# A one-column SBUF tile and a Pool memset into it ahead of each row gather of the relation layer

A Trainium2 kernel in raw Bass, reviewed for correctness before it was run.

## The reference

~~~python
import numpy as np
import jax
import jax.numpy as jnp
def _softmax(x, axis=-1):
    return jax.nn.softmax(x, axis=axis)
def _gelu(x):
    return jax.nn.gelu(x, approximate=True)
def _silu(x):
    return jax.nn.silu(x)
def _sigmoid(x):
    return jax.nn.sigmoid(x)
def _layernorm(x, axis=-1, eps=1e-05):
    m = jnp.mean(x, axis=axis, keepdims=True)
    v = jnp.var(x, axis=axis, keepdims=True)
    return (x - m) / jnp.sqrt(v + eps)
def _scatter_add(tgt, idx, src, axis=0):
    return tgt.at[idx].add(src)
def _segment_sum(src, seg, n):
    return jax.ops.segment_sum(src, seg, n)
kernel_name = 'mk_gnn_preln_d2_gnn_r16_192b42'
def setup_inputs(seed: int=0):
    np.random.seed(seed)
    _w = jnp.asarray
    def _rec_inputs():
        import jax
        import jax.numpy as jnp
        _gk = jax.random.key(seed)
        x = -0.0006008 + 1.001 * jax.random.normal(jax.random.fold_in(_gk, 1), (3125, 256), jnp.float32)
        src = jax.random.randint(jax.random.fold_in(_gk, 2), (100000,), 0, 3125, jnp.int32)
        dst = jnp.minimum((3125 * jax.random.uniform(jax.random.fold_in(_gk, 3), (100000,)) ** 2.0).astype(jnp.int32), 49999)
        _o = jnp.argsort(dst, stable=True)
        src = src[_o]
        dst = dst[_o]
        edge_attr_64 = 0.000312547 + 1.00004 * jax.random.normal(jax.random.fold_in(_gk, 12), (100000, 64), jnp.float32)
        edge_type_16 = jax.random.randint(jax.random.fold_in(_gk, 14), (100000,), 0, 16, jnp.int32)
        return (x, src, dst, edge_attr_64, edge_type_16)
    x, src, dst, edge_attr_64, edge_type_16 = _rec_inputs()
    def _L0_gnn_setup():
        import jax, jax.numpy as jnp
        import numpy as np
        N, E, H, DE = (625, 15625, 256, 64)
        EPS = 1e-05
        def _lin_init(k, fan_in, shape):
            s = 1.0 / np.sqrt(fan_in)
            return jax.random.uniform(k, shape, jnp.float32, -s, s)
        key = jax.random.key(seed)
        ks = jax.random.split(key, 12)
        x = jax.random.normal(ks[0], (N, H), jnp.float32)
        edge_index = jax.random.randint(ks[1], (2, E), 0, N)
        edge_attr = jax.random.normal(ks[2], (E, DE), jnp.float32)
        d_in = H + DE
        W1 = _lin_init(ks[3], d_in, (d_in, H))
        b1 = _lin_init(ks[4], d_in, (H,))
        W2 = _lin_init(ks[5], H, (H, H))
        b2 = _lin_init(ks[6], H, (H,))
        Wg = _lin_init(ks[7], d_in, (d_in, H))
        bg = _lin_init(ks[8], d_in, (H,))
        gamma = jnp.ones((H,), jnp.float32)
        beta = jnp.zeros((H,), jnp.float32)
        return {'x': x, 'edge_index': edge_index, 'edge_attr': edge_attr, 'W1': W1, 'b1': b1, 'W2': W2, 'b2': b2, 'Wg': Wg, 'bg': bg, 'gamma': gamma, 'beta': beta}
    _L0_gnn_all = _L0_gnn_setup()
    _L0_gnn_in = {k: v for k, v in _L0_gnn_all.items() if k in ('W1', 'b1', 'W2', 'b2', 'Wg', 'bg', 'gamma', 'beta')}
    del _L0_gnn_all
    def _L1_gnn_setup():
        import jax, jax.numpy as jnp
        import numpy as np
        from jax.ops import segment_sum
        N_NODES = 625
        N_EDGES = 10000
        IN_FEAT = 256
        OUT_FEAT = 256
        NUM_RELS = 16
        def _inv_degree(idx, n):
            deg = segment_sum(jnp.ones(idx.shape[0], dtype=jnp.float32), idx, num_segments=n)
            return jnp.where(deg > 0, 1.0 / deg, 0.0)
        def _typed_pass(feat, W, bias, src_idx, dst_idx, etypes, norm_per_edge, n):
            proj = jnp.einsum('ni,rio->rno', feat, W)
            m = proj[etypes, src_idx] + bias
            m = m * norm_per_edge[:, None]
            return segment_sum(m, dst_idx, num_segments=n)
        key = jax.random.key(seed)
        ks = jax.random.split(key, 8)
        feat = jax.random.normal(ks[0], (N_NODES, IN_FEAT), dtype=jnp.float32)
        Wf = jax.random.normal(ks[1], (NUM_RELS, IN_FEAT, OUT_FEAT), dtype=jnp.float32)
        Wb = jax.random.normal(ks[2], (NUM_RELS, IN_FEAT, OUT_FEAT), dtype=jnp.float32)
        loop_weight = jax.random.normal(ks[3], (IN_FEAT, OUT_FEAT), dtype=jnp.float32)
        forward_bias = jnp.zeros((OUT_FEAT,), dtype=jnp.float32)
        backward_bias = jnp.zeros((OUT_FEAT,), dtype=jnp.float32)
        self_bias = jnp.zeros((OUT_FEAT,), dtype=jnp.float32)
        src = jax.random.randint(ks[4], (N_EDGES,), 0, N_NODES, dtype=jnp.int32)
        dst = jax.random.randint(ks[5], (N_EDGES,), 0, N_NODES, dtype=jnp.int32)
        etypes = jax.random.randint(ks[6], (N_EDGES,), 0, NUM_RELS, dtype=jnp.int32)
        return {'feat': feat, 'Wf': Wf, 'Wb': Wb, 'loop_weight': loop_weight, 'forward_bias': forward_bias, 'backward_bias': backward_bias, 'self_bias': self_bias, 'src': src, 'dst': dst, 'etypes': etypes, 'use_dis_weight': 0, 'drop_out': 0}
    _L1_gnn_all = _L1_gnn_setup()
    _L1_gnn_in = {k: v for k, v in _L1_gnn_all.items() if k in ('Wf', 'Wb', 'loop_weight', 'forward_bias', 'backward_bias', 'self_bias')}
    del _L1_gnn_all
    return {'x': x, 'src': src, 'dst': dst, 'edge_attr_64': edge_attr_64, 'edge_type_16': edge_type_16, 'L0_gnn_W1': _L0_gnn_in['W1'], 'L0_gnn_b1': _L0_gnn_in['b1'], 'L0_gnn_W2': _L0_gnn_in['W2'], 'L0_gnn_b2': _L0_gnn_in['b2'], 'L0_gnn_Wg': _L0_gnn_in['Wg'], 'L0_gnn_bg': _L0_gnn_in['bg'], 'L0_gnn_gamma': _L0_gnn_in['gamma'], 'L0_gnn_beta': _L0_gnn_in['beta'], 'L1_gnn_Wf': _L1_gnn_in['Wf'], 'L1_gnn_Wb': _L1_gnn_in['Wb'], 'L1_gnn_loop_weight': _L1_gnn_in['loop_weight'], 'L1_gnn_forward_bias': _L1_gnn_in['forward_bias'], 'L1_gnn_backward_bias': _L1_gnn_in['backward_bias'], 'L1_gnn_self_bias': _L1_gnn_in['self_bias']}
def reference(x, src, dst, edge_attr_64, edge_type_16, L0_gnn_W1, L0_gnn_b1, L0_gnn_W2, L0_gnn_b2, L0_gnn_Wg, L0_gnn_bg, L0_gnn_gamma, L0_gnn_beta, L1_gnn_Wf, L1_gnn_Wb, L1_gnn_loop_weight, L1_gnn_forward_bias, L1_gnn_backward_bias, L1_gnn_self_bias):
    import jax
    import jax.numpy as jnp
    def _L0_gnn_ref(x, edge_index, edge_attr, W1, b1, W2, b2, Wg, bg, gamma, beta):
        import jax, jax.numpy as jnp
        import numpy as np
        N, E, H, DE = (625, 15625, 256, 64)
        EPS = 1e-05
        def _lin_init(k, fan_in, shape):
            s = 1.0 / np.sqrt(fan_in)
            return jax.random.uniform(k, shape, jnp.float32, -s, s)
        src, dst = (edge_index[0], edge_index[1])
        ei = jnp.concatenate([x[src], edge_attr], axis=-1)
        core = jnp.maximum(ei @ W1 + b1, 0.0) @ W2 + b2
        gate = jax.nn.sigmoid(ei @ Wg + bg)
        msg = gate * core
        agg = jax.ops.segment_sum(msg, dst, num_segments=x.shape[0])
        out = agg + x
        mu = jnp.mean(out, axis=-1, keepdims=True)
        var = jnp.var(out, axis=-1, keepdims=True)
        out = (out - mu) * jax.lax.rsqrt(var + EPS) * gamma + beta
        return out
    def _L1_gnn_ref(feat, Wf, Wb, loop_weight, forward_bias, backward_bias, self_bias, src, dst, etypes, use_dis_weight, drop_out):
        import jax, jax.numpy as jnp
        import numpy as np
        from jax.ops import segment_sum
        N_NODES = 625
        N_EDGES = 10000
        IN_FEAT = 256
        OUT_FEAT = 256
        NUM_RELS = 16
        def _inv_degree(idx, n):
            deg = segment_sum(jnp.ones(idx.shape[0], dtype=jnp.float32), idx, num_segments=n)
            return jnp.where(deg > 0, 1.0 / deg, 0.0)
        def _typed_pass(feat, W, bias, src_idx, dst_idx, etypes, norm_per_edge, n):
            proj = jnp.einsum('ni,rio->rno', feat, W)
            m = proj[etypes, src_idx] + bias
            m = m * norm_per_edge[:, None]
            return segment_sum(m, dst_idx, num_segments=n)
        n = feat.shape[0]
        norm_f = _inv_degree(dst, n)[dst]
        m_forward = _typed_pass(feat, Wf, forward_bias, src, dst, etypes, norm_f, n)
        norm_b = _inv_degree(src, n)[src]
        m_backward = _typed_pass(feat, Wb, backward_bias, dst, src, etypes, norm_b, n)
        s = feat @ loop_weight
        s = s + s + self_bias
        return s + m_forward + m_backward
    edge_index = jnp.stack([src, dst])
    h = jnp.maximum(_layernorm(x, axis=-1), 0.0)
    x = x + _L0_gnn_ref(h, edge_index, edge_attr_64, L0_gnn_W1, L0_gnn_b1, L0_gnn_W2, L0_gnn_b2, L0_gnn_Wg, L0_gnn_bg, L0_gnn_gamma, L0_gnn_beta)
    h = jnp.maximum(_layernorm(x, axis=-1), 0.0)
    x = x + _L1_gnn_ref(h, L1_gnn_Wf, L1_gnn_Wb, L1_gnn_loop_weight, L1_gnn_forward_bias, L1_gnn_backward_bias, L1_gnn_self_bias, src, dst, edge_type_16, 0, 0)
    return x
_drawn_inputs = setup_inputs
def setup_inputs(seed=0):
    import zlib
    import numpy as np
    out = dict(_drawn_inputs(seed))
    spreads = {'L0_gnn_gamma': (1.0, 0.2),
     'L0_gnn_beta': (0.0, 0.1),
     'L1_gnn_forward_bias': (0.0, 0.8),
     'L1_gnn_backward_bias': (0.0, 0.8),
     'L1_gnn_self_bias': (0.0, 0.8)}
    factors = {'L0_gnn_bg': 6.03}
    for name, (base, spread) in spreads.items():
        noise = np.random.default_rng([zlib.crc32(name.encode()), seed]).standard_normal(out[name].shape)
        drawn = base * np.exp(spread * noise) if base else spread * noise
        out[name] = jnp.asarray(drawn.astype(out[name].dtype))
    for name, factor in factors.items():
        out[name] = (out[name] * factor).astype(out[name].dtype)
    return out
~~~

## The kernel before

This version passed the check below.

Parts that the change does not touch are left out, as marked.

~~~python
import concourse.bass as bass
from concourse import mybir
from contextlib import ExitStack
F32 = mybir.dt.float32
F32R = mybir.dt.float32r
I32 = mybir.dt.int32
ALU = mybir.AluOpType
ACT = mybir.ActivationFunctionType
AX = mybir.AxisListType
RMAX = bass.bass_isa.ReduceOp.max
P = 128
NODES, H, DE, RELS = 3125, 256, 64, 16
EDGES = 100000
NB = -(-NODES // P)
NPAD = NB * P
LAST = NODES - (NB - 1) * P
J = 4
SE = J * P
ST = -(-EDGES // SE)
COLS = ST * J
HK = H // P
AW = H + 2
NQ = RELS
EPS = 1e-5
NW = 12
XA = 10
GB = 5
TS = 4
OB = 6
SI = COLS // 8
S1 = 12
T1 = 2 * SI + NQ // 2 + 1
S2 = SI // 4 + 1
T2 = T1 + 2 * SI + 4
RG = 4
RI = P // RG
RR = COLS // RG
RP = ST // RG
GS = 4
QS = 24
RS = 12
HS = 6
RF = 8
assert ST == GS + QS * NQ // 2 and QS % GS == 0 and QS == NB - 1
assert ST % 2 == 0 and NQ % 2 == 0 and NB % 5 == 0 and (NB - 1) % OB == 0
assert ST % GS == 0 and COLS % RG == 0 and ST % RG == 0 and SI == S1 * (NQ // 2) + 2 == 2 * (S2 + QS)
assert (ST - GS) % RS == 0 and (ST - GS) % (2 * RF) == 0 and 2 * QS % RF == 0
def gnn_program(nc, x, dst_l, src_l, typ_l, ea_t, W1, b1, W2, b2, Wg, bg, gamma, beta,
                Wrel, Wl, fbias, bbias, sbias, out):
    ptab = nc.dram_tensor("ptab", (NPAD, 2 * H), F32, kind="Internal").ap()
    proj = [nc.dram_tensor(f"proj{d}", (RELS * NPAD, H), F32, kind="Internal").ap() for d in range(2)]
    sorted1 = nc.dram_tensor("sorted1", (P, COLS), F32, kind="Internal").ap()
    sorted2 = nc.dram_tensor("sorted2", (P, COLS), F32, kind="Internal").ap()
    ctx = ExitStack()
    with ctx:
        def sb(name, shape, dt=F32):
            return ctx.enter_context(nc.sbuf_tensor(name, shape, dt))
        def pb(name, shape):
            return ctx.enter_context(nc.psum_tensor(name, shape, F32))
        def sem(name):
            return ctx.enter_context(nc.semaphore(name))
        res = sb("res", [P, NB, H])
        acc = sb("acc", [P, NB, AW])
        stats = sb("stats", [P, NB, 6])
        mv = sb("mv", [P, NB, 2])
        rstd = sb("rstd", [P, NB])
        nmr = sb("nmr", [P, NB])
        inv = sb("inv", [P, NB])
        eps_t = sb("eps_t", [P, 1])
        ones_c = sb("ones_c", [P, 1])
        ws = sb("ws", [P, 2, 2, 2 * H], F32R)
        w2s = ws[:, 0, :, :].rearrange("p c (k f) -> p c k f", k=HK)
        wbs = ws[:, 1, :, :]
        bias_k = sb("bias_k", [P, 2, H], F32R)
        ones_k = sb("ones_k", [P, P], F32R)
        some = sb("some", [P, NB])
        rows_a = sb("rows_a", [P, 4 * H])
        brow, gamma_b, beta_b = rows_a[:, 0:2 * H], rows_a[:, 2 * H:3 * H], rows_a[:, 3 * H:4 * H]
        rows_b = sb("rows_b", [P, 4 * H])
        fbias_b, sbias_b = rows_b[:, 0:H], rows_b[:, H:2 * H]
        ident = sb("ident", [P, P])
        iota = sb("iota", [P, P])
        base = sb("base", [P, NB])
        dst_f = sb("dst_f", [P, COLS])
        src_f = sb("src_f", [P, COLS])
        row_src = sb("row_src", [P, COLS], I32)
        src_t = sb("src_t", [P, COLS], I32)
        key = sb("key", [P, COLS])
        srt = sb("srt", [P, COLS])
        row_dst = sb("row_dst", [P, COLS], I32)
        tops = sb("tops", [P, 8 * S2])
        win = [sb(f"win{k}", [1, ST], I32) for k in range(2)]
        slot = sb("slot", [P, GS, J], I32)
        onehot = sb("onehot", [P, 3, J, P])
        fa = sb("fa", [P, 10240])
        pbuf = fa[:, 0:4096].rearrange("p (a j f) -> p a j f", a=2, j=J)
        gate = fa[:, 4096:6144].rearrange("p (a j f) -> p a j f", a=2, j=J)
        ea = fa[:, 8192:8192 + SE].rearrange("p (a e) -> p a e", a=2)
        dst_i, typ_i = (fa[:, n * COLS:(n + 1) * COLS].bitcast(I32) for n in range(2))
        wbraw = fa[:, 2400:2912]
        tstage = fa[:, 4096:4096 + TS * 512].rearrange("p (a f) -> p a f", a=TS)
        scr = [fa[:, 1568:1568 + COLS], fa[:, 3072:3072 + COLS]]
        w2raw = fa[:, 7232:7744]
        wtop = fa[:, 9216:10240].rearrange("p (k f) -> p k f", k=HK)
        bias_raw = fa[0:2, 6144:6144 + 2 * H].rearrange("p (d f) -> p d f", d=2)
        bias_raw2 = fa[DE:DE + 2, 6144:6144 + H].rearrange("p (d f) -> p d f", d=1)
        gbuf = [t.rearrange("p (j f) -> p j f", j=J) for t in
                [fa[:, n * J * H:(n + 1) * J * H] for n in range(GS)]
                + [rows_a[:, :], ws[:, 1, :, :].bitcast(F32).rearrange("p c f -> p (c f)"), rows_b[:, :],
                   ws[:, 0, :, :].bitcast(F32).rearrange("p c f -> p (c f)")]]
        pstage = [fa[:, 4224 + n * 512:4736 + n * 512].rearrange("p (r f) -> p r f", r=2) for n in range(5)]
        wlraw = fa[:, 7232:7744]
        src_blk = fa[:, 7232:7232 + COLS]
        wraw = fa[:, 8192:10240].rearrange("p (a k r f) -> p a k r f", a=2, k=HK, r=2)
        wred = fa[:, 6800:6800 + 2 * ST].rearrange("p (a s) -> p a s", a=2)
        ohf = onehot[:, :, :, :].rearrange("p a j n -> p a (j n)")
        wex = [t.rearrange("p (a s) -> p a s", a=2) for t in (ohf[0:1, 1, 0:2 * ST], fa[0:1, 7624:7624 + 2 * ST])]
        wall = [t.rearrange("p (a s) -> p a s", a=2) for t in (ohf[:, 2, 0:2 * ST], fa[:, 7232:7232 + 2 * ST])]
        hr = sb("hr", [P, 16896], F32R)
        uT = hr[:, 0:4096].rearrange("p (a c h k e) -> p a c h k e", a=2, c=2, h=2, k=HK)
        eas = hr[:, 4096:5120].rearrange("p (a c e) -> p a c e", a=2, c=2)
        HALVES = (slice(0, DE), slice(DE, 2 * DE))
        msg_all = hr[:, 5120:5120 + 4 * J * AW].rearrange("p (a c j f) -> p a c j f", a=2, c=2, j=J)
        msg_counts = hr[:, 5120:5120 + 4 * J * AW].bitcast(F32).rearrange("p (a c j f) -> p a c j f", a=2, c=2, j=J)[:, :, 0, :, H:AW]
        msg = msg_all[:, :, :, :, 0:H]
        onehot0 = hr[:, 9248:9248 + 3 * SE].rearrange("p (a j n) -> p a j n", a=3, j=J)
        hT = hr[:, 0:12800].rearrange("p (c k n) -> p c k n", c=2, k=HK)
        wsp = hr[:, 12800:16896].rearrange("p (a c k f) -> p a c k f", a=2, c=2, k=HK)
        wtops = hr[:, 12800:14848].rearrange("p (c k f) -> p c k f", c=2, k=HK)
        hTt = hr[:, 14848:15872].rearrange("p (a c k n) -> p a c k n", a=2, c=2, k=HK)
        slot_iota, slot_base = srt[:, 0:P].bitcast(I32), srt[:, P:P + NB].bitcast(I32)
        raw2 = hr[:, 0:RS * J * AW].bitcast(F32).rearrange("p (a j f) -> p a j f", a=RS, j=J)
        onehot2 = [fa[:, c:c + 2 * SE].rearrange("p (j n) -> p j n", j=J) for c in (8192, 9216, 4224, 5248, 2064, 3096)]
        further_onehot = fa[:, 6272:6272 + SE].rearrange("p (j n) -> p j n", j=J)
        PARTS = ((1, 0), (0, 1), (0, 0))
        pu = pb("pu", [P, HK, SE])
        pg = pb("pg", [P, J, H])
        pc = pb("pc", [P, J, H])
        pa = pb("pa", [P, 2, SE])
        pslots = [pu[:, 0, :], pu[:, 1, :], pg[:, 0:2, :].rearrange("p j f -> p (j f)"),
                  pg[:, 2:4, :].rearrange("p j f -> p (j f)"), pc[:, 0:2, :].rearrange("p j f -> p (j f)")]
        pair_sums = [pu[:, :, :], pg[:, :, :].rearrange("p (a j) f -> p a (j f)", a=2), pa[:, :, :]]
        further_sums = pc[:, 0:2, :].rearrange("p j f -> p (j f)")
        iota_p, fbias_p = pc[:, 2, :], pc[:, 3, :]
        s_memset = sem("s_memset")
        s_x = [sem(f"s_xin{k}") for k in range(2)]
        s_wt = sem("s_wt")
        s_wthi = sem("s_wthi")
        s_wtlo = sem("s_wtlo")
        s_thi = sem("s_thi")
        s_xlast = sem("s_xlast")
        s_idx = sem("s_idx")
        s_w = sem("s_w")
        s_xzero = sem("s_xzero")
        s_dve = sem("s_dve")
        s_pool = sem("s_pool")
        s_go = sem("s_go")
        s_var = [sem(f"s_var{k}") for k in range(3)]
        s_std = [sem(f"s_std{k}") for k in range(3)]
        s_norm = [sem(f"s_norm{k}") for k in range(3)]
        s_x1 = sem("s_x1")
        s_w2 = sem("s_w2")
        s_split = sem("s_split")
        s_eah = sem("s_eah")
        s_eal = sem("s_eal")
        s_ulo = sem("s_ulo")
        s_hhi = sem("s_hhi")
        s_whi = sem("s_whi")
        s_wlo = sem("s_wlo")
        s_h = [sem(f"s_h{k}") for k in range(3)]
        s_tr = [sem(f"s_tr{k}") for k in range(2)]
        s_hT = [sem(f"s_hT{k}") for k in range(2)]
        s_tab = sem("s_tab")
        s_tabc = sem("s_tabc")
        s_tabst = [sem(f"s_tabst{k}") for k in range(TS)]
        s_wmm = [sem(f"s_wmm{k}") for k in range(2)]
        s_wall = [sem(f"s_wall{k}") for k in range(2)]
        s_win = [sem(f"s_win{k}") for k in range(2)]
        s_ready = sem("s_ready")
        s_sort = sem("s_sort")
        s_step = sem("s_step")
        s_out1 = sem("s_out1")
        s_in1 = sem("s_in1")
        s_out2 = sem("s_out2")
        s_plan = sem("s_plan")
        s_gath = [[sem(f"s_gath{k}_{h}") for h in range((2, RF, RS)[k])] for k in range(3)]
        s_back = sem("s_back")
        s_ea = [sem(f"s_ea{k}") for k in range(2)]
        s_u = sem("s_u")
        s_relu = sem("s_relu")
        s_g = sem("s_g")
        s_gsum = sem("s_gsum")
        s_gate = sem("s_gate")
        s_core = sem("s_core")
        s_msg = sem("s_msg")
        s_mhi = sem("s_mhi")
        s_mlo = sem("s_mlo")
        s_oh = [sem(f"s_oh{k}") for k in range(3)]
        s_agg = [sem(f"s_agg{k}") for k in range(3)]
        s_add = [sem(f"s_add{k}") for k in range(3)]
        s_xoh = [sem(f"s_xoh{k}") for k in range(3)]
        s_xadd = [sem(f"s_xadd{k}") for k in range(3)]
        s_ones = sem("s_ones")
        s_xagg = [sem(f"s_xagg{k}") for k in range(3)]
        s_self = sem("s_self")
        s_sb = sem("s_sb")
        s_selfadd = sem("s_selfadd")
        s_zero = [sem(f"s_zero{k}") for k in range(2)]
        s_wrel = [sem(f"s_wrel{k}") for k in range(2)]
        s_proj = sem("s_proj")
        s_pev = [sem(f"s_pev{k}") for k in range(5)]
        s_pst = [sem(f"s_pst{k}") for k in range(5)]
        s_g1 = [sem(f"s_g1_{k}") for k in range(2)]
        s_mean = sem("s_mean")
        s_final = sem("s_final")
        s_out = sem("s_out")
        block = ctx.enter_context(nc.Block())
        def past(s, n):
            return not isinstance(s, int) or s >= n
        def group(g):
            return range(GB * g, GB * (g + 1))
        def turned(k, b):
            bank = (pa[:, 0, 0:H], pa[:, 1, 0:H], pc[:, 2, :])[b % (3 if k else 2)]
            return bank.rearrange("p (k n) -> p k n", k=HK)
        def evacuate(eng, copy, q, b):
            n = b % 5
            eng.wait_ge(s_proj, NB * q + b + 1)
            if b >= 5:
                eng.wait_ge(s_pst[n], 16 * (5 * q + b // 5))
            elif past(q, 1):
                eng.wait_ge(s_pst[n], 16 * 5 * q)
            copy(pstage[n].rearrange("p r f -> p (r f)"), pslots[n]).then_inc(s_pev[n], 1)
        def supertiles(eng):
            yield 0, 0, 0
            yield 1, 1, 0
            with eng.Fori(0, ST // 2 - 1) as i:
                yield 2 * i + 2, 0, i + 1
                yield 2 * i + 3, 1, i + 1
        def windows_of(eng, k, s, n):
            _, words = nc.values_load_multi_w_load_instructions(
                win[k][0:1, bass.ds(s, n)], engines=(eng.engine,), min_val=0, max_val=(1 << 24) - 1,
                skip_runtime_bounds_check_because="the program packs them")
            return [(bounded(eng, w & 31), bounded(eng, (w >> 5) & 31), (w >> 10) & 0x3FFF) for w in words]
        def bounded(eng, v):
            return eng.snap(nc.s_assert_within(v, 0, NB - 1, skip_runtime_bounds_check_because="they are blocks' numbers"))
        def quads(eng):
            for n in range(GS):
                yield n, n, 0
            with eng.Fori(1, ST // GS) as i:
                for n in range(GS):
                    yield GS * i + n, n, i
        @block.sync
        def _(sp):
            for c, (b0, b1_) in enumerate(((0, XA), (XA, NB - 1))):
                sp.dma_start(res[:, b0:b1_, :], x[b0 * P:b1_ * P, :].rearrange("(b p) f -> p b f", p=P)).then_inc(s_x[c], 16)
            sp.wait_ge(s_xzero, 1)
            sp.dma_start(res[0:LAST, NB - 1, :], x[(NB - 1) * P:NODES, :]).then_inc(s_xlast, 16)
            for t, a in ((gamma_b, gamma), (beta_b, beta), (sbias_b, sbias), (fbias_b, fbias)):
                sp.dma_start(t[:, :], a.to_broadcast([P, H])).then_inc(s_w, 16)
            for b in range(NB):
                sp.wait_ge(s_tabc, b + 1)
                sp.dma_start(ptab[b * P:(b + 1) * P, :], tstage[:, b % TS, :]).then_inc(s_tabst[b % TS], 16)
            sp.wait_ge(s_tab, NB)
            sp.wait_ge(s_ready, 1)
            for s, par, pair in supertiles(sp):
                if past(s, 2):
                    sp.wait_ge(s_eal, s - 1)
                sp.dma_start(ea[:, par, :], ea_t[bass.ds(s, 1), :, :].rearrange("o d e -> (o d) e")).then_inc(s_ea[par], 16)
            wv = Wrel.rearrange("(q r) (k p) f -> q p k r f", r=2, p=P)
            pv = [proj[d].rearrange("(q r b p) f -> q p b r f", r=2, b=NB, p=P) for d in range(2)]
            def load_weights(q, par):
                for kk in range(HK):
                    sp.dma_start(wraw[:, par, kk, :, :],
                                 wv[bass.ds(q, 1), :, kk, :, :].rearrange("q p r f -> (q p) r f")).then_inc(s_wrel[par], 16)
            def store_projections(q, d):
                for b in range(NB):
                    n = b % 5
                    sp.wait_ge(s_pev[n], 5 * q + b // 5 + 1)
                    sp.dma_start(pv[d][bass.ds(q - d * (NQ // 2), 1), :, b, :, :].rearrange("q p r f -> (q p) r f"),
                                 pstage[n]).then_inc(s_pst[n], 16)
            def relations(i, d, last=False):
                for u in range(2):
                    q = 2 * i + u
                    store_projections(q, d)
                    if not last:
                        sp.wait_ge(s_wlo, q + 1)
                        load_weights(q + 2, u)
            sp.wait_ge(s_core, ST)
            load_weights(0, 0)
            load_weights(1, 1)
            sp.wait_ge(s_add[0], ST)
            sp.dma_start(wlraw.rearrange("p (k f) -> p k f", k=HK), Wl.rearrange("(k p) f -> p k f", p=P)).then_inc(s_w2, 16)
            with sp.Fori(0, NQ // 4) as i:
                relations(i, 0)
            sp.wait_ge(s_sort, T1)
            sp.dma_start(sorted1, srt[:, :]).then_inc(s_out1, 16)
            sp.wait_ge(s_out1, 16)
            for g in range(RG):
                sp.dma_start(key[g * RI:(g + 1) * RI, :].rearrange("i (k r) -> i k r", r=RR),
                             sorted1.rearrange("(k i) (g r) -> g i k r", i=RI, r=RR)[g]).then_inc(s_in1, 16)
            with sp.Fori(NQ // 4, NQ // 4 + 2) as i:
                relations(i, 1)
            sp.wait_ge(s_sort, T2)
            sp.dma_start(sorted2, srt[:, :]).then_inc(s_out2, 16)
            sp.wait_ge(s_out2, 16)
            for g in range(RG):
                for q in range(P // RI):
                    sp.dma_start(key[q * RI:(q + 1) * RI, g * J * RP:(g + 1) * J * RP].rearrange("i (s j) -> i s j", j=J),
                                 sorted2.rearrange("(g i) (s q j) -> g q i s j", i=RI, q=P // RI, j=J)[g, q]).then_inc(s_back, 16)
            with sp.Fori(NQ // 4 + 2, NQ // 2 - 1) as i:
                relations(i, 1)
            relations(NQ // 2 - 1, 1, last=True)
            for n in range(5):
                sp.wait_ge(s_pst[n], 16 * 5 * NQ)
            for b in range(0, NB - 1, OB):
                sp.wait_ge(s_final, b + OB)
                sp.dma_start(out[b * P:(b + OB) * P, :].rearrange("(b p) f -> p b f", p=P), res[:, b:b + OB, :]).then_inc(s_out, 16)
            sp.wait_ge(s_final, NB)
            sp.dma_start(out[(NB - 1) * P:NODES, :], res[0:LAST, NB - 1, :]).then_inc(s_out, 16)
            sp.wait_ge(s_out, 16 * ((NB - 1) // OB + 1))
        @block.gpsimd
        def _(pool):
            nc.gpsimd.iota(slot_iota, pattern=[[1, P]], base=0, channel_multiplier=0)
            nc.gpsimd.iota(slot_base, pattern=[[P, NB]], base=0, channel_multiplier=0)
            nc.gpsimd.memset(ident[:, :], 0.0).then_inc(s_pool, 1)
            pool.wait_ge(s_pool, 1)
            nc.gpsimd.affine_select(out=ident[:, :], in_=ident[:, :], compare_op=ALU.not_equal, fill=1.0,
                                    base=0, pattern=[[-1, P]], channel_multiplier=1).then_inc(s_memset, 1)
            def reduce_windows(k):
                pool.wait_ge(s_wmm[k], 1)
                nc.gpsimd.partition_all_reduce(wall[k].rearrange("p a s -> p (a s)"),
                                               wred.rearrange("p a s -> p (a s)"), P, RMAX).then_inc(s_wall[k], 1)
            for k in range(3):
                for c, more in ((s_xoh[k], 0), (s_xagg[k], 0), (s_xadd[k], 1)):
                    pool.sem_inc(c, NB + more)
            reduce_windows(0)
            for k in range(TS):
                pool.wait_ge(s_tabst[k], 16 * -(-(NB - k) // TS))
            pool.wait_ge(s_idx, 48)
            nc.gpsimd.tensor_copy(slot[:, 0:2, :].rearrange("p a j -> p (a j)"), src_t[:, 0:2 * J]).then_inc(s_plan, 1)
            pool.wait_ge(s_ready, 1)
            def gather_nodes(s, n):
                if past(s, 2):
                    pool.wait_ge(s_u, s - 1)
                    pool.wait_ge(s_gsum, s - 1)
                pool.wait_ge(s_plan, s if past(s, 2) else 1)
                pool.sem_inc(s_go, 1)
                for j in range(J):
                    if j == J // 2 and past(s, 3):
                        pool.wait_ge(s_msg, s - 2)
                        pool.sem_inc(s_go, 1)
                    pool.indirect_dma_start(pbuf[:, n % 2, j, :], None, ptab[:, :],
                                            bass.IndirectOffsetOnAxis(ap=slot[:, n, j:j + 1], axis=0)
                                            ).then_inc(s_gath[0][n % 2], 16)
                    if not isinstance(s, int) or s + 2 < ST:
                        of = s + 2 if isinstance(s, int) else pool.snap(nc.s_assert_within(s + 2, 0, ST - 1, skip_runtime_bounds_check_because="the last are left out"))
                        last = nc.gpsimd.tensor_copy(slot[:, (n + 2) % GS, j:j + 1], src_t[:, bass.ds(J * of + j, 1)])
                        if j == J - 1:
                            last.then_inc(s_plan, 1)
            for n in range(GS):
                gather_nodes(n, n)
            with pool.Fori(1, ST // GS - 1) as i:
                for n in range(GS):
                    gather_nodes(GS * i + n, n)
            for n in range(GS):
                gather_nodes(ST - GS + n, n)
            pool.wait_ge(s_zero[0], 1)
            def gather_rows(buffer, table, rows, s, landed):
                for j in range(J):
                    pool.indirect_dma_start(buffer[:, j, 0:H], None, table,
                                            bass.IndirectOffsetOnAxis(ap=rows[:, J * s + j:J * s + j + 1], axis=0)
                                            ).then_inc(landed, 16)
            for n in range(5):
                pool.wait_ge(s_pst[n], 16 * 5 * (NQ // 2))
            pool.wait_ge(s_sb, 1)
            for s in range(ST):
                if s >= RF:
                    pool.wait_ge(s_agg[1], s - RF + 2)
                if s == RF - 1:
                    pool.wait_ge(s_self, NB)
                gather_rows(gbuf[s % RF], proj[0][:, :], row_src, s, s_gath[1][s % RF])
            reduce_windows(1)
            for n in range(5):
                pool.wait_ge(s_pst[n], 16 * 5 * NQ)
            for s in range(ST):
                if s >= RS:
                    pool.wait_ge(s_agg[2], s - RS + 2)
                gather_rows(raw2[:, s % RS, :, :], proj[1][:, :], row_dst, s, s_gath[2][s % RS])
        @block.scalar
        def _(act):
            def sqrt_var(k, g, b0, b1_):
                act.wait_ge(s_var[k], g + 1)
                nc.scalar.activation(rstd[:, b0:b1_], mv[:, b0:b1_, 1], ACT.Sqrt, bias=eps_t[:, 0:1]).then_inc(s_std[k], 1)
            def normalise(k, b, src, func):
                if k == 0 and b in (0, XA):
                    act.wait_ge(s_norm[k], 1 + b // XA)
                elif k == 2 and b % GB == 0:
                    act.wait_ge(s_norm[k], b // GB + 1)
                nc.scalar.activation(acc[:, b, 0:H], src[:, b, 0:H], func, bias=nmr[:, b:b + 1],
                                     scale=rstd[:, b:b + 1]).then_inc(s_h[k], 1)
            for n, w in enumerate((W1, Wg)):
                act.dma_start(wtop[:, :, n * H:(n + 1) * H], w[0:H, :].rearrange("(k p) f -> p k f", p=P)).then_inc(s_wt, 16)
            for n, b in enumerate((b1, bg)):
                act.dma_start(brow[:, n * H:(n + 1) * H], b.to_broadcast([P, H])).then_inc(s_wt, 16)
            for t, a in ((dst_i, dst_l), (src_t, src_l), (typ_i, typ_l)):
                act.dma_start(t[:, :], a).then_inc(s_idx, 16)
            for n, w in enumerate((W1, Wg)):
                for h in range(2):
                    act.dma_start(wbraw[h * DE:(h + 1) * DE, n * H:(n + 1) * H], w[H:H + DE, :]).then_inc(s_w, 16)
            act.dma_start(w2raw.rearrange("p (k f) -> p k f", k=HK), W2.rearrange("(k p) f -> p k f", p=P)).then_inc(s_w, 16)
            for d, bias in enumerate((b2, bbias)):
                act.dma_start(bias_raw[:, d, :], bias.to_broadcast([2, H])).then_inc(s_w, 16)
            act.dma_start(bias_raw2[:, 0, :], b2.to_broadcast([2, H])).then_inc(s_w, 16)
            def table_high(b):
                act.wait_ge(s_tr[0], b + 1)
                if b >= 2:
                    act.wait_ge(s_tab, b - 1)
                nc.scalar.copy(hTt[:, b % 2, 0, :, :], pa[:, b % 2, 0:H].rearrange("p (k n) -> p k n", k=HK)).then_inc(s_thi, 1)
            act.wait_ge(s_wt, 64)
            nc.scalar.copy(wtops[:, 0, :, :], wtop).then_inc(s_wthi, 1)
            sqrt_var(0, 0, 0, XA)
            normalise(0, 0, res, ACT.Relu)
            normalise(0, 1, res, ACT.Relu)
            for b in range(NB):
                if b == 6:
                    sqrt_var(0, 1, XA, NB)
                if b + 2 < NB:
                    normalise(0, b + 2, res, ACT.Relu)
                table_high(b)
            def features_high(s, par, pair):
                act.wait_ge(s_ea[par], 16 * (pair + 1))
                if past(s, 2):
                    act.wait_ge(s_u, s - 1)
                    act.wait_ge(s_g, s - 1)
                nc.scalar.copy(eas[:, par, 0, :], ea[:, par, :]).then_inc(s_eah, 1)
            def relu_high(s, par):
                act.wait_ge(s_u, s + 1)
                if past(s, 2):
                    act.wait_ge(s_core, s - 1)
                for h in range(2):
                    last = nc.scalar.activation(uT[:, par, 0, h, :, :].rearrange("p k e -> p (k e)"), pu[:, h, :], ACT.Relu)
                last.then_inc(s_relu, 1)
            def gates(s, par):
                act.wait_ge(s_gsum, s + 1)
                nc.scalar.activation(gate[:, par, :, :], gate[:, par, :, :], ACT.Sigmoid).then_inc(s_gate, 1)
            def messages_high(s, par):
                act.wait_ge(s_msg, s + 1)
                if past(s, 2):
                    act.wait_ge(s_add[0], s - 1)
                nc.scalar.copy(msg[:, par, 0, :, :], gate[:, par, :, :]).then_inc(s_mhi, 1)
            def l0_quad(r, first=False, last=False):
                for u in range(GS):
                    if not (last and u == GS - 1):
                        features_high(GS * r + u + 1, 1 - u % 2, 2 * r + (u + 1) // 2)
                    relu_high(GS * r + u, u % 2)
                    gates(GS * r + u, u % 2)
                    if u or not first:
                        messages_high(GS * r + u - 1, 1 - u % 2)
            act.wait_ge(s_idx, 48)
            features_high(0, 0, 0)
            l0_quad(0, first=True)
            with act.Fori(1, ST // GS - 1) as r:
                l0_quad(r)
            l0_quad(ST // GS - 1, last=True)
            messages_high(ST - 1, 1)
            def transposed_high(b):
                act.wait_ge(s_tr[1], b + 1)
                nc.scalar.copy(hT[:, 0, :, b * P:(b + 1) * P], turned(1, b)).then_inc(s_hhi, 1)
            def relations(i, next_i):
                for u in range(2):
                    if next_i is True or u == 0:
                        weights_high(2 * i + u + 1, 1 - u, i + u)
                    for b in range(NB):
                        evacuate(act, nc.scalar.copy, 2 * i + u, b)
            def weights_high(q, par, half):
                act.wait_ge(s_wrel[par], 16 * HK * (half + 1))
                if past(q, 2):
                    act.wait_ge(s_proj, NB * (q - 1))
                nc.scalar.copy(wsp[:, par, 0, :, :].rearrange("p k f -> p (k f)"),
                               wraw[:, par, :, :, :].rearrange("p k r f -> p (k r f)")).then_inc(s_whi, 1)
            def node_group(g):
                if g < NB // GB:
                    sqrt_var(1, g, GB * g, GB * (g + 1))
                if g == 0:
                    weights_high(0, 0, 0)
                for n in range(GB + 1):
                    if 1 <= g <= NB // GB and n < GB:
                        normalise(2, group(g - 1)[n], res, ACT.Relu)
                    if g >= 2 and n >= 1:
                        evacuate(act, nc.scalar.copy, 0, group(g - 2)[n - 1])
                    if 1 <= g <= NB // GB and n >= 1:
                        transposed_high(group(g - 1)[n - 1])
                if g < NB // GB:
                    sqrt_var(2, g, GB * g, GB * (g + 1))
                elif g == NB // GB:
                    weights_high(1, 1, 0)
            for g in range(NB // GB + 2):
                node_group(g)
            weights_high(2, 0, 1)
            for b in range(NB):
                evacuate(act, nc.scalar.copy, 1, b)
            with act.Fori(1, NQ // 4) as i:
                relations(i, True)
            with act.Fori(NQ // 4, NQ // 2 - 1) as i:
                relations(i, True)
            relations(NQ // 2 - 1, False)
            for b in range(NB):
                act.wait_ge(s_mean, b + 1)
                nc.scalar.copy(acc[:, b, :], iota[:, 0:1].to_broadcast([P, AW])).then_inc(s_zero[1], 1)
        @block.tensor
        def _(pe):
            def transposes(k, b):
                pe.wait_ge(s_h[2 * k], b + 1)
                buffers = 3 if k else 2
                if b >= buffers:
                    pe.wait_ge(s_hT[k], b - buffers + 1)
                for kk in range(HK):
                    last = nc.tensor.transpose(turned(k, b)[:, kk, :], acc[:, b, kk * P:(kk + 1) * P], ident[:, :])
                last.then_inc(s_tr[k], 1)
            def table(b):
                pe.wait_ge(s_hT[0], b + 1)
                if b >= 2:
                    pe.wait_ge(s_tabc, b - 1)
                for n, (a, c) in enumerate(PARTS):
                    for kk in range(HK):
                        last = nc.tensor.matmul(pu[:, b % 2, :], hTt[:, b % 2, a, kk, :], wtops[:, c, kk, :],
                                                start=(n == kk == 0), stop=(n == 2 and kk == HK - 1))
                last.then_inc(s_tab, 1)
            def own(b):
                if b >= 2:
                    pe.wait_ge(s_selfadd, b - 1)
                for n, (a, c) in enumerate(PARTS):
                    for kk in range(HK):
                        last = nc.tensor.matmul(pa[:, b % 2, 0:H], hT[:, a, kk, b * P:(b + 1) * P], w2s[:, c, kk, :],
                                                start=(n == kk == 0), stop=(n == 2 and kk == HK - 1))
                last.then_inc(s_self, 1)
            pe.wait_ge(s_memset, 1)
            transposes(0, 0)
            pe.wait_ge(s_wtlo, 1)
            for b in range(NB):
                if b + 1 < NB:
                    transposes(0, b + 1)
                table(b)
            pe.wait_ge(s_tabc, NB)
            pe.wait_ge(s_ready, 1)
            def core_bias(s):
                if past(s, 1):
                    pe.wait_ge(s_msg, s)
                for h, half in enumerate(HALVES):
                    nc.tensor.matmul(pc[:, 2 * h:2 * h + 2, :], ones_k[half, :], bias_k[half, 0:1, :].to_broadcast([DE, 2, H]),
                                     start=True, stop=False)
            def edge_products(s, par, pair):
                pe.wait_ge(s_eal, s + 1)
                if past(s, 1):
                    pe.wait_ge(s_gsum, s)
                for jj in range(2):
                    for n, (a, c) in enumerate(PARTS):
                        for h, half in enumerate(HALVES):
                            last = nc.tensor.matmul(pg[:, 2 * h + jj, :], eas[half, par, a, jj * P:(jj + 1) * P],
                                                    wbs[half, c, H:2 * H], start=(jj == n == 0), stop=(jj == 1 and n == 2))
                last.then_inc(s_g, 1)
                if past(s, 1):
                    pe.wait_ge(s_ulo, s)
                for kk in range(HK):
                    for n, (a, c) in enumerate(PARTS):
                        for h, half in enumerate(HALVES):
                            nc.tensor.matmul(pu[:, h, kk * SE // 2:(kk + 1) * SE // 2], wbs[half, c, kk * P:(kk + 1) * P],
                                             eas[half, par, a, :], start=(kk == n == 0), stop=False)
                if past(s, 2):
                    core_bias(s - 1)
# ... lines 571 to 1171 left out
_INS = ['x', 'dst_l', 'src_l', 'typ_l', 'ea_t', 'W1', 'b1', 'W2', 'b2', 'Wg', 'bg', 'gamma', 'beta',
        'Wrel', 'Wl', 'fbias', 'bbias', 'sbias']
def kernel(**inputs):
# ... lines 1175 to 1197 left out
    for name in _INS:
        a = np.ascontiguousarray(named[name])
        arrays["in_" + name] = a
        args.append(nc.dram_tensor("in_" + name, a.shape, mybir.dt.from_np(a.dtype), kind="ExternalInput").ap())
    args.append(nc.dram_tensor("out_0", (NODES, H), F32, kind="ExternalOutput").ap())
# ... lines 1203 to 1206 left out
~~~

## The change

The relation layer fetches projected rows with one indirect DMA per 128 edges, all issued by the Pool engine through `gather_rows`. This version puts a very small Pool instruction, a memset of a spare `[P, 1]` tile, in front of every one of those gathers. The Pool stream in both relation passes then alternates compute and DMA, as `gather_nodes` already does with its slot copies. The tile carries no data, so the results are meant to stay the same.

~~~diff
--- before.py
+++ after.py
@@ -67,8 +67,9 @@
         nmr = sb("nmr", [P, NB])
         inv = sb("inv", [P, NB])
         eps_t = sb("eps_t", [P, 1])
         ones_c = sb("ones_c", [P, 1])
+        spare = sb("spare", [P, 1])
         ws = sb("ws", [P, 2, 2, 2 * H], F32R)
         w2s = ws[:, 0, :, :].rearrange("p c (k f) -> p c k f", k=HK)
         wbs = ws[:, 1, :, :]
         bias_k = sb("bias_k", [P, 2, H], F32R)
@@ -366,8 +367,9 @@
                 gather_nodes(ST - GS + n, n)
             pool.wait_ge(s_zero[0], 1)
             def gather_rows(buffer, table, rows, s, landed):
                 for j in range(J):
+                    nc.gpsimd.memset(spare[:, 0:1], 0.0)
                     pool.indirect_dma_start(buffer[:, j, 0:H], None, table,
                                             bass.IndirectOffsetOnAxis(ap=rows[:, J * s + j:J * s + j + 1], axis=0)
                                             ).then_inc(landed, 16)
             for n in range(5):
~~~

## The check

The check is the build for the chip, then a run in the instruction-level simulator with its race detector on. The run must end, and the outputs must be finite and agree with the reference within bounds. The ways it can end:

A. it passes
B. a data race: two accesses to the same memory (SBUF, PSUM or DRAM) that nothing orders, a PSUM bank conflict among them
C. a semaphore race: a wait that different increments can meet, or an increment or clear that is not ordered with a wait and can change what the wait sees
D. deadlock or hang: instructions wait on each other for ever, whether the build finds the cycle, the simulator stops, or the run times out
E. NaN or inf turns up in an output or on the way
F. wrong values: finite, but they differ from the reference by more than the check allows
G. a read of memory that was never written or still holds another tile's data, or an access out of bounds
H. the build refuses the kernel: no space, an operand or instruction that the hardware rules do not allow, or a check of the builder such as low-precision accumulation
I. the chip stops the program with an error

## The review, before the run

The edit adds one allocation and one instruction inside `gather_rows`. That function runs `ST` = 196 times per pass, with `J` = 4 gathers each, over two passes. This makes 1568 memsets, all in unrolled Python loops.

**Ordering on `spare` (least trusted).** The only accesses are `nc.gpsimd.memset(spare[:, 0:1], 0.0)`, repeated. Nobody reads the tile, so no read-after-write or write-after-read exists. What remains is write-after-write on one engine, with no increment on the memsets and no wait between consecutive memsets in a trip.
- The kernel does order a same-engine dependence elsewhere: `memset(ident[:, :], 0.0).then_inc(s_pool, 1)` is followed by `pool.wait_ge(s_pool, 1)`. There, however, `affine_select` reads what the memset wrote.
- The Trainium skill's GPSIMD reference says the eight cores are not ordered against each other by consecutive Pool instructions. It also says core k serves partitions 16k to 16k+15 of each instruction. Two memsets of the same column therefore have each byte written by the same core in program order.
- The start of the Pool block already relies on in-order completion. The two `iota` writes carry no increment of their own and are published through a later instruction.
- A detector that demands a semaphore even for same-engine write-after-write would report this at the second gather. That is the main way to fail.

**SBUF space.** Summing the visible allocations per partition:
- `hr` 67584, `fa` 40960, `acc` 25800, `res` 25600.
- Seven `COLS` arrays at 3136 each, 21952 together.
- `ws` 8192, `rows_a` plus `rows_b` 8192, `onehot` 6144, `bias_k` 2048.
- The remaining small tensors bring the total to 211748 bytes.

Padding each tensor to 32 bytes gives about 212032, and `spare` raises that to 212064. The Trainium skill's SBUF page gives 224 KiB less 16 KiB of DMA scratch, which is 212992. About 950 bytes stay free, apart from any constants the builder allocates. It is tight but it fits.

**Shifted addresses.** `spare` sits before `ws`, so later tensors move by 4 or 32 bytes. All of them hold 4-byte elements and stay element-aligned. The aliases (`gbuf`, `raw2`, `onehot2`) are views of their parent tensors and move with them. Safe.

**Gather destinations.** `pool.wait_ge(s_agg[1], s - RF + 2)` and `pool.wait_ge(s_agg[2], s - RS + 2)` still precede the whole `gather_rows` call. If such a wait ends up carried by the memset, the Pool stream is in order and the DMA behind it is still held. The `s == RF - 1` wait on `s_self` also stays ahead of the first use of `ws[:, 0]` as a buffer. Safe.

**Semaphore counts.** The memset increments nothing. Each supertile still adds 4 × 16 = 64 to its own `s_gath[k][lane]`, so every consumer's target is unchanged. Safe.

**Deadlock.** The memset waits on nothing new. The SBUF port shared with VectorE is held only for the length of an instruction, so contention costs time and cannot form a cycle. The extra 1568 instructions are too few to threaten the run time. Safe.

**Legality.** It is a 128-partition, one-element fp32 SBUF memset on Pool with no PSUM operand. Pool compute between indirect DMAs is already proven by the `tensor_copy` inside `gather_nodes`. Safe.

**Uninitialised reads and numerics.** `spare` is never read. The index columns `row_src` and `row_dst`, the tables and the destinations are untouched, so the values should be identical to those of the version that passed.

The remaining doubt is how strictly same-engine rewrites are judged. Same-engine ordering is normally needed for a read of fresh data, and none occurs here.

Chances: A 73%, B 17%, C 1%, D 2%, E 0.5%, F 1%, G 1%, H 4%, I 0.5%.

Forecast: A.

## The result

The version failed with a data race.

~~~text
RaceCondition: Single-core race (core 0)
WRITE(spare) without proper synchronization with prior op WRITE(spare) which is Pool instruction #1573, but this WRITE is only synchronized with Pool instructions through #1564.
Prior Instruction I-1528 :  PL Memset wait:S[s_sb]>=1 out=[dt.float32@spare_set:[[1, 128], [1, 1]]] mode=Const constant=0 
Current Instruction I-1532 :  PL Memset out=[dt.float32@spare_set:[[1, 128], [1, 1]]] mode=Const constant=0 
~~~

## The repair

A later version passed the same check. Against the failing version:

~~~diff
--- before.py
+++ after.py
@@ -62,19 +62,19 @@
         res = sb("res", [P, NB, H])
         acc = sb("acc", [P, NB, AW])
         stats = sb("stats", [P, NB, 6])
         mv = sb("mv", [P, NB, 2])
         rstd = sb("rstd", [P, NB])
         nmr = sb("nmr", [P, NB])
         inv = sb("inv", [P, NB])
         eps_t = sb("eps_t", [P, 1])
         ones_c = sb("ones_c", [P, 1])
-        spare = sb("spare", [P, 1])
+        spare = sb("spare", [P, COLS], mybir.dt.uint8)
         ws = sb("ws", [P, 2, 2, 2 * H], F32R)
         w2s = ws[:, 0, :, :].rearrange("p c (k f) -> p c k f", k=HK)
         wbs = ws[:, 1, :, :]
         bias_k = sb("bias_k", [P, 2, H], F32R)
         ones_k = sb("ones_k", [P, P], F32R)
         some = sb("some", [P, NB])
         rows_a = sb("rows_a", [P, 4 * H])
         brow, gamma_b, beta_b = rows_a[:, 0:2 * H], rows_a[:, 2 * H:3 * H], rows_a[:, 3 * H:4 * H]
         rows_b = sb("rows_b", [P, 4 * H])
@@ -149,18 +149,19 @@
         s_wthi = sem("s_wthi")
         s_wtlo = sem("s_wtlo")
         s_thi = sem("s_thi")
         s_xlast = sem("s_xlast")
         s_idx = sem("s_idx")
         s_w = sem("s_w")
         s_xzero = sem("s_xzero")
         s_dve = sem("s_dve")
         s_pool = sem("s_pool")
+        s_spare = sem("s_spare")
         s_go = sem("s_go")
         s_var = [sem(f"s_var{k}") for k in range(3)]
         s_std = [sem(f"s_std{k}") for k in range(3)]
         s_norm = [sem(f"s_norm{k}") for k in range(3)]
         s_x1 = sem("s_x1")
         s_w2 = sem("s_w2")
         s_split = sem("s_split")
         s_eah = sem("s_eah")
         s_eal = sem("s_eal")
@@ -362,32 +363,33 @@
                 gather_nodes(n, n)
             with pool.Fori(1, ST // GS - 1) as i:
                 for n in range(GS):
                     gather_nodes(GS * i + n, n)
             for n in range(GS):
                 gather_nodes(ST - GS + n, n)
             pool.wait_ge(s_zero[0], 1)
             def gather_rows(buffer, table, rows, s, landed):
                 for j in range(J):
-                    nc.gpsimd.memset(spare[:, 0:1], 0.0)
+                    nc.gpsimd.memset(spare[:, J * s + j:J * s + j + 1], 0).then_inc(s_spare, 1)
                     pool.indirect_dma_start(buffer[:, j, 0:H], None, table,
                                             bass.IndirectOffsetOnAxis(ap=rows[:, J * s + j:J * s + j + 1], axis=0)
                                             ).then_inc(landed, 16)
             for n in range(5):
                 pool.wait_ge(s_pst[n], 16 * 5 * (NQ // 2))
             pool.wait_ge(s_sb, 1)
             for s in range(ST):
                 if s >= RF:
                     pool.wait_ge(s_agg[1], s - RF + 2)
                 if s == RF - 1:
                     pool.wait_ge(s_self, NB)
                 gather_rows(gbuf[s % RF], proj[0][:, :], row_src, s, s_gath[1][s % RF])
             reduce_windows(1)
+            pool.wait_ge(s_spare, COLS)
             for n in range(5):
                 pool.wait_ge(s_pst[n], 16 * 5 * NQ)
             for s in range(ST):
                 if s >= RS:
                     pool.wait_ge(s_agg[2], s - RS + 2)
                 gather_rows(raw2[:, s % RS, :, :], proj[1][:, :], row_dst, s, s_gath[2][s % RS])
         @block.scalar
         def _(act):
             def sqrt_var(k, g, b0, b1_):
~~~

## Which parts matter

Each of these was run through the same check:

- only the part of the repair at lines 71 to 71 (from `spare = sb("spare", [P, 1])`) of the failing version: failed with a data race, as before
- only the part of the repair at lines 158 to 158 (from `s_go = sem("s_go")`) of the failing version: failed with a data race, as before
- the repair without its part at lines 71 to 71 (from `spare = sb("spare", [P, 1])`) of the failing version: was refused by the build ("IndexError: slice (Some(1), Some(2), None) for dimension 1 is out of range [0, 1] for [128, 1] /   line 1207, in kernel: gnn_program(nc, *args) /   line 323, in gnn_program: @block.gpsimd")
- the repair without its part at lines 371 to 371 (from `nc.gpsimd.memset(spare[:, 0:1], 0.0)`) of the failing version: failed with a data race, as before
- the repair without its part at lines 385 to 385 (from `for n in range(5):`) of the failing version: failed with a data race, as before

## Why

**The fault.** The line `nc.gpsimd.memset(spare[:, 0:1], 0.0)` writes the same column every time it runs. With `ST` = 196 and `J` = 4, that is 784 writes per pass and 1568 over the two passes. None carries an increment, so no wait can name a memset's completion directly.

Inside `gather_rows` there is no wait at all. The waits in the first pass sit in the caller: `if s >= RF:` and `if s == RF - 1:`, with `RF` = 8. At `s` = 0 neither applies, so the Pool block meets no wait between the memsets for `j` = 0 and `j` = 1. The indirect DMA between them increments `landed`, and Pool does not wait on that there.

**How the message comes about.** The prior instruction carries `wait:S[s_sb]>=1`. The statement `pool.wait_ge(s_sb, 1)` stands directly before the first pass, so this is the memset of `s` = 0, `j` = 0. The current one carries no wait, and the next write of `spare` in code order is `s` = 0, `j` = 1.

The tool numbers the first memset Pool instruction #1573. It finds the second synchronised with Pool only through #1564, which is earlier. The detector does not take program order on Pool as ordering two writes of one byte. It wants a completion that has been waited for, and it reports the first pair it meets.

**What the repair does.** It has four places that act together.

- `spare` becomes `[P, COLS]` and the memset writes `spare[:, J * s + j:J * s + j + 1]`. Within one pass `J * s + j` runs from 0 to 783 with no repeat, so no two memsets of a pass overlap. That removes the reported pair.
- The second pass uses the same 784 columns again. Each memset now adds 1 to `s_spare`, and `pool.wait_ge(s_spare, COLS)` stands between the passes. The first pass adds exactly 784. The second pass's increments come after the wait on the same engine, so they cannot help to meet it.

**What the runs of parts show.**

- Widening the tile alone still raced, because the memset still wrote column 0.
- The part with the new semaphore alone still raced, since nothing incremented it or waited on it.
- The repair with the old memset line still raced: that line rewrites column 0 and increments nothing, so in that run the wait on `s_spare` could never be met.
- The repair without the wait between the passes also raced. By the code, the only overlap left there is the second pass on the first. The `s_wmm`, `s_pst` and `s_agg` waits around it therefore did not order the two passes for the detector.
- Without the wider tile the build refused the index for column 1. That only shows that the two lines belong together.

The first pass is cured by having no overlap. The second is cured by a true completion wait. Neither hides an access from the check.

**What is not settled.** The new column and the increment are in one part, so they were not run apart. By the code, the increment only serves the later wait. The change to `uint8` was not tested by itself. It keeps the tile at 784 bytes per partition, where fp32 would take 3136, and the review estimated about 950 bytes free. A wait on `s_spare` after every memset into the one-column tile should also order the writes (not run). No message was printed for the runs of parts that raced, and the printed lines do not show what #1564 is.

## On a chip

Harm on a chip looks unlikely: every memset writes the same zero and no printed line reads `spare`, so any order leaves the same bytes. The Trainium skill's GPSIMD Engine Reference adds that each core serves its own 16 partitions, and that the measured stale case is a read of partitions which another core wrote. No chip run is shown, so this rests on the code and that page.

## The review in hindsight

The review named the cause and chose another letter. It marked ordering on `spare` as least trusted and said that a strict detector "would report this at the second gather", which is where the report came. It then gave B 17% and forecast A.

The step that went wrong is "Same-engine ordering is normally needed for a read of fresh data, and none occurs here." This was an assumption about the detector, and no line of code closed it. The fact that each byte is written "by the same core in program order" bears on the chip, not on what the detector accepts.

The supporting precedent was weak. The two `iota` writes go to `srt[:, 0:P]` and `srt[:, P:P + NB]`, which do not overlap, so they say nothing about rewriting one address.

The `ident` example was read only halfway. `affine_select` has `out=ident[:, :]` as well as `in_=ident[:, :]`, so its wait on `s_pool` covers a rewrite too. In `gather_nodes` the reused `slot` columns are also fenced, by `s_plan`. Both patterns involve a read as well, so they are a warning and not proof. Still, the printed Pool code offered no accepted unfenced rewrite to lean on.

Nothing in the report contradicts the review's points on space, legality and semaphore counts: the build accepted the kernel, and the one race reported was on `spare`.

## What to carry to other kernels

When an instruction is put into a loop of a kernel that places its own semaphores, check its output against its own earlier trips, even if the data is a dummy that nobody reads. This race detector reported two writes of one address on one engine when no waited-for completion lay between them. Give each trip its own bytes, or add an increment and a wait before the bytes are used again, and do the same check between passes. A precedent for missing synchronisation counts only if its accesses really overlap.
